# A change to a kernel

A Trainium2 kernel in raw Bass for eight cores. Each change is traced through the code before it is run; then its result is given, and at the end why.

## The inputs

The reference program's inputs, by name, type and shape, before any split over the cores:

~~~text
x: float32 [4, 256, 128]
ctx_1024: float32 [4, 512, 128]
L0_attn_wq: float32 [128, 8, 128]
L0_attn_wk: float32 [128, 8, 128]
L0_attn_wv: float32 [128, 8, 128]
L0_attn_wo: float32 [8, 128, 128]
L0_xattn_cos: float32 [512, 32]
L0_xattn_sin: float32 [512, 32]
L0_xattn_ln_lat_g: float32 [128]
L0_xattn_ln_lat_b: float32 [128]
L0_xattn_ln_ctx_g: float32 [128]
L0_xattn_ln_ctx_b: float32 [128]
L0_xattn_Wq: float32 [128, 1024]
L0_xattn_Wkv: float32 [128, 2048]
L0_xattn_Wo: float32 [1024, 128]
L0_xattn_bo: float32 [128]
L0_ffn_ln1_w: float32 [128]
L0_ffn_ln1_b: float32 [128]
L0_ffn_ln2_w: float32 [128]
L0_ffn_ln2_b: float32 [128]
L0_ffn_Wqkv: float32 [128, 384]
L0_ffn_bqkv: float32 [384]
L0_ffn_Wo: float32 [128, 128]
L0_ffn_bo: float32 [128]
L0_ffn_gate_W: float32 [128, 8]
L0_ffn_fc1_w: float32 [8, 512, 128]
L0_ffn_fc1_b: float32 [8, 512]
L0_ffn_fc2_w: float32 [8, 128, 512]
L0_ffn_fc2_b: float32 [8, 128]
~~~

## The kernel

This version passes the check below. Parts that the changes do not touch are left out, as marked.

~~~python
from collections import namedtuple
from contextlib import ExitStack
import numpy as np
import concourse.bass as bass
from concourse import mybir
F32 = mybir.dt.float32
F32R = mybir.dt.float32r
BF16 = mybir.dt.bfloat16
U32 = mybir.dt.uint32
ALU = mybir.AluOpType
ACT = mybir.ActivationFunctionType
AX = mybir.AxisListType
CORES = 8
P = 128
D = 128
B, S = 4, 256
NT = S // P
SC = 512
CT = SC // P
AH = 8
XH, XD = 16, 64
XQ = XH // 4
XS = 2 * XQ
FH, FD = 16, 8
FG = FH // 4
E, FF = 8, 512
FT = FF // P
EPS = 1e-5
MASKED = -1e30
CLIP_LO, CLIP_HI = float(np.exp(np.float32(-11.0))), float(np.exp(np.float32(11.0)))
C_ID, C_MASK, C_IOTA, C_LOW = 0, P, 3 * P, 3 * P + E
N_CONST = C_LOW + 2
V_CTX, V_LAT, V_LN1, V_LN2, V_BQ, V_BK = 0, 2, 4, 6, 8, 8 + FG
N_VEC = V_BK + FG
W1, W2, WB = 0, FF, 2 * FF
N_EXP = 2 * FF + FT
Norm = namedtuple("Norm", "raw stats eps rstd out stat mv r n")
Norm2 = namedtuple("Norm2", "sum raw stats eps rstd out first stat mv v r")
def wait(eng, sem, n):
    if n > 0:
        eng.wait_ge(sem, n)
def build_program(nc, a, out):
    with ExitStack() as ctx:
        build(nc, ctx, a, out)
def build(nc, ctx, a, out):
    def sb(name, shape, dt=F32):
        return ctx.enter_context(nc.sbuf_tensor(name, shape, dt))
    def sem(name):
        return ctx.enter_context(nc.semaphore(name))
    def sems(text):
        return [sem(n) for n in text.split()]
    PS = ctx.enter_context(nc.psum_tensor("PS", [P, 8, 512], F32))
    def bank(i):
        return PS[:, i, :]
    def mm3(pe, o, w_hi, w_lo, m_hi, m_lo, start=True, stop=True):
        pe.matmul(o, w_hi, m_hi, start=start, stop=False)
        pe.matmul(o, w_hi, m_lo, start=False, stop=False)
        return pe.matmul(o, w_lo, m_hi, start=False, stop=stop)
    def keep_clock(pe, n, o):
        for _ in range(n):
            pe.matmul(o, idle[:, 0:P], idle[:], start=True, stop=True)
# ... lines 62 to 112 left out
    OT = v_sb[:].rearrange("p t (u n) -> p (t u) n", n=S)
# ... lines 114 to 123 left out
    fmx, fden, frd = (sb(n, [P, 2, 4]) for n in ("fmx", "fden", "frd"))
    foT, frT = sb("foT", [P, 2, P]), sb("frT", [P, 2, P])
    gate_w = sb("gate_w", [P, E])
    fc2_b = sb("fc2_b", [E, D])
# ... lines 128 to 144 left out
    LATE = 16 * 8
    def norm_of(name, n):
        return Norm(*(sem(f"{name}_{s}") for s in ("raw", "stats", "eps", "rstd", "out")),
                    sb(f"{name}_stat", [P, n, 6]), sb(f"{name}_mv", [P, n, 2]),
                    sb(f"{name}_r", [P, n]), n)
    def norm2_of(name):
        return Norm2(*(sem(f"{name}_{s}") for s in ("sum", "raw", "stats", "eps", "rstd", "out", "first")),
                     sb(f"{name}_stat", [P, NT, 6]), sb(f"{name}_mv", [P, NT, 2]),
                     sb(f"{name}_v", [P, 2, NT]), sb(f"{name}_r", [P, 2, NT]))
    ln_c, ln_3, ln_o = (norm_of(*x) for x in (("lnc", CT), ("ln3", 1), ("lno", 1)))
    ln_1, ln_2 = norm2_of("ln1"), norm2_of("ln2")
    def ln_stats(dve, ln, src):
        for t in range(ln.n):
            dve.bn_stats(ln.stat[:, t, :], src[:, t, :]).then_inc(ln.raw, 1)
        for t in range(ln.n):
            dve.wait_ge(ln.raw, t + 1)
            dve.bn_aggr(ln.mv[:, t, :], ln.stat[:, t, :]).then_inc(ln.stats, 1)
        dve.wait_ge(ln.stats, ln.n)
        dve.tensor_scalar(ln.r[:], ln.mv[:, :, 1], EPS, None, ALU.add).then_inc(ln.eps, 1)
    def ln_rstd(pool, ln):
        pool.wait_ge(ln.eps, 1)
        pool.tensor_tensor(ln.r[:], ln.r[:], half[:, 0:ln.n], ALU.pow).then_inc(ln.rstd, 1)
    def ln_apply(dve, ln, src, dst):
        dve.wait_ge(ln.rstd, 1)
        for t in range(ln.n):
            dve.tensor_scalar(dst[:, t, :], src[:, t, :], ln.mv[:, t, 0:1], ln.r[:, t:t + 1],
                              ALU.subtract, ALU.mult).then_inc(ln.out, 1)
    def ln2_stats(dve, ln, src):
        for t in range(NT):
            dve.wait_ge(ln.sum, t + 1)
            dve.bn_stats(ln.stat[:, t, :], src[:, t, :]).then_inc(ln.raw, 1)
        for t in range(NT):
            dve.wait_ge(ln.raw, t + 1)
            dve.bn_aggr(ln.mv[:, t, :], ln.stat[:, t, :]).then_inc(ln.stats, 1)
        dve.wait_ge(ln.stats, NT)
        dve.tensor_scalar(ln.v[:, 0, :], ln.mv[:, :, 1], 1.0 + EPS, EPS * EPS, ALU.mult, ALU.add).then_inc(ln.eps, 1)
        dve.tensor_scalar(ln.v[:, 1, :], ln.mv[:, :, 1], EPS, None, ALU.add).then_inc(ln.eps, 1)
    def ln2_rstd(pool, ln, i):
        pool.wait_ge(ln.eps, i + 1)
        pool.tensor_tensor(ln.r[:, i, :], ln.v[:, i, :], half[:, 0:NT], ALU.pow).then_inc(ln.rstd, 1)
    def ln2_apply(dve, ln, i, src, dst, tiles, done):
        dve.wait_ge(ln.rstd, i + 1)
        for t in range(tiles):
            dve.tensor_scalar(dst[:, t, :], src[:, t, :], ln.mv[:, t, 0:1], ln.r[:, i, t:t + 1],
                              ALU.subtract, ALU.mult).then_inc(done, 1)
# ... lines 190 to 199 left out
    f_wq, f_qb, f_lb, f_T, f_act, f_QK, f_V, f_hid, f_std, f_zero, f_vsb, m2_x2b = sems(
        "f_wq f_qb f_lb f_T f_act f_QK f_V f_hid f_std f_zero f_vsb m2_x2b")
    g_S, g_max, g_exp, g_rd, g_R, g_rT, g_PT, g_pTa, g_pTv, g_O, g_oT, g_Y = sems(
        "g_S g_max g_exp g_rd g_R g_rT g_PT g_pTa g_pTv g_O g_oT g_Y")
    d_x3, d_res, d_T, d_nT, d_G, d_gl, d_top, d_ti, d_tf, d_w, d_e, d_one, d_g, d_gT, d_gTs, d_B = sems(
        "d_x3 d_res d_T d_nT d_G d_gl d_top d_ti d_tf d_w d_e d_one d_g d_gT d_gTs d_B")
    e_H, e_gelu, e_Y, e_acc = sems("e_H e_gelu e_Y e_acc")
    KV = [("key", 0, 0), ("key", 0, 1), ("key", 1, 0), ("key", 1, 1), ("value", 0, 0), ("value", 0, 1),
          ("value", 0, 2), ("key", 2, 0), ("value", 0, 3), ("key", 2, 1), ("value", 1, 0), ("value", 1, 1),
          ("key", 3, 0), ("value", 1, 2), ("key", 3, 1), ("value", 1, 3)]
    KV_BANK = [2] * 7 + [7, 0, 1, 2, 0, 7, 0, 2, 5]
    KV_MID = {3: 0, 8: 6, 9: 8}
    KV_END = {3: 1, 4: 2, 5: 3, 6: 4, 7: 5, 8: 7, 9: 9}
    KV_NORM, KV_LATE = range(10, 15), range(15, 16)
    KV_DVE = [j for j, (kind, n, _) in enumerate(KV) if kind == "key" and n >= 2]
    KV_ACT = [j for j in range(len(KV)) if j not in KV_DVE]
    XK, XV = 0, 1024
    XW_CHUNKS = [XK, XK + 512, XV, XV + 512]
    POOL_ROPE = {4: ((0, 0), (0, 1)), 5: ((0, 2),), 6: ((0, 3), (0, 4)), 7: ((0, 5), (1, 0)), 8: ((1, 1),),
                 9: ((1, 2), (1, 3))}
    POOL_XW = {1: 0, 3: 1, 5: 2, 8: 3}
    JOINED = 2
    SUM_ORDER = (0, 2, 1, 3)
    def rotated(n):
        return 2 * SUM_ORDER.index(n) + 2
    def out_bank(n):
        return (7, 2)[n % 2]
    def query_place(n, part):
        return (1 - part, 0) if n == 0 else (1, part * S)
    def kv_columns(j):
        kind, n, part = KV[j]
        return slice(XK + 256 * n + P * part, XK + 256 * n + P * part + P) if kind == "key" else \
            slice(XV + 512 * n, XV + 512 * n + 512)
    IDLE_START, IDLE_ROPE, IDLE_LN2, IDLE_T, IDLE_S, IDLE_LN3 = 5, 6, 10, 3, 6, 8
    QK_BANK = (0, 1, 2, 7)
    def factors_place(g):
        return (7, (g + 1) * P) if g < FG - 1 else (3, 0)
    def xw_step(k):
        return {3: 1, 4: 2, 6: 3}.get(k)
    with nc.Block() as block:
# ... lines 240 to 242 left out
            def aw_part(c):
                sp.dma_start(aw[:, c * 512:(c + 1) * 512], a["a_w"][c]).then_inc(in_aw[c], 16)
            def xw_part(c):
                cs = slice(c * 512, c * 512 + 512)
                sp.dma_start(xw[:, cs], a["x_w"][:, cs]).then_inc(in_xw[c], 16)
            def wvo_part(g):
                sp.dma_start(awvo[:, g], a["a_wvo"][g]).then_inc(in_wvo[g], 16)
# ... lines 250 to 280 left out
        def _(pe):
            QK, CB, SB, PT, YB, WV = 0, 2, 3, 5, 6, 7
            def drained(j):
                if j in KV_DVE:
                    pe.wait_ge(x_kprod, KV_DVE.index(j) + 1)
                else:
                    pe.wait_ge(x_kvout, KV_ACT.index(j) + 1)
# ... lines 288 to 305 left out
            def value_output_weights(g):
                pe.wait_ge(in_wvo[g], 16)
                wait(pe, a_vsb, 2 * g)
                for j in range(4):
                    last = pe.matmul(PS[:, WV, j * P:(j + 1) * P], awvo[:, g, 0, j, :], awvo[:, g, 1, j, :],
                                     start=True, stop=True)
                last.then_inc(a_W, 1)
            pe.wait_ge(p_idle, 1)
            keep_clock(pe, IDLE_START, bank(YB))
            def head_scores(u):
                pe.wait_ge(p_mask, 2)
                pe.wait_ge(a_sum, u + 1)
                wait(pe, a_prob, 2 * u - 2)
                s = PS[:, SB + u % 2, 0:3 * P]
                q, kk = rot[:, u % 2, 0, 0:S], rot[:, u % 2, 0, S:2 * S]
                pe.matmul(s, ident16[:], mask16[:, 0:3, :], start=True, stop=False, skip_group_check=True)
                pe.matmul(s[:, 0:S], q[:, 0:P], kk, start=False, stop=False, skip_group_check=True)
                pe.matmul(s[:, S:3 * P], q[:, P:S], kk[:, P:S], start=False, stop=True,
                          skip_group_check=True).then_inc(a_S, 1)
            def head_values(g, t):
                pe.wait_ge(p_xT, 2)
                pe.wait_ge(a_wvlo, g + 1)
                wait(pe, a_vsb, 2 * g + t)
                ts = slice(t * P, (t + 1) * P)
                mm3(pe, bank(WV), xT_hi[:, ts], xT_lo[:, ts], wvo_hi[:], wvo_lo[:]).then_inc(a_V, 1)
            def head_rows(u):
                pe.wait_ge(in_xT, 16)
                pe.wait_ge(in_aw[u // 2], 16)
                wait(pe, a_rot, u - 1)
                for j in range(2):
                    ws = slice(u * 256 + j * P, u * 256 + j * P + P)
                    last = pe.matmul(PS[:, QK + u % 2, j * S:(j + 1) * S], aw[:, ws], xT[:], start=True, stop=True)
                last.then_inc(a_qk, 1)
            head_rows(0)
            head_rows(1)
            keep_clock(pe, IDLE_ROPE, bank(YB))
            for k in range(1, AH + 4):
                if k == 1:
                    head_scores(0)
                    value_output_weights(0)
                u = k + 1
                if u < AH:
                    head_rows(u)
                if k == 1:
                    pe.wait_ge(ln_c.out, CT)
                    for t in range(CT):
                        last = pe.transpose(PS[:, CB, t * P:(t + 1) * P], ctx_tok[:, t, :], ident)
                    last.then_inc(c_T, 1)
                if k == 4:
                    value_output_weights(1)
                u = k - 3
                if 0 <= u < AH:
                    pe.wait_ge(a_prob, 2 * u + 2)
                    wait(pe, a_pT, u)
                    for j in range(3):
                        last = pe.transpose(PS[:, PT, j * P:(j + 1) * P],
                                            prob[:, u % 2, j * P:(j + 1) * P], ident)
                    last.then_inc(a_PT, 1)
                u = k - 4
                if 0 <= u < AH:
                    pe.wait_ge(a_pT, u + 1)
                    pe.wait_ge(a_vsb, 2 * (u // 4) + 2)
                    hs = slice(u * D, (u + 1) * D)
                    for j, (i, t) in enumerate(((0, 0), (0, 1), (1, 1))):
                        last = pe.matmul(PS[:, YB, i * D:(i + 1) * D], pT[:, u % 2, j * P:(j + 1) * P],
                                         v_sb[:, t, hs], start=(u == 0 and j == 0),
                                         stop=(u == AH - 1 and j > 0), skip_group_check=True)
                    last.then_inc(a_PV, 1)
                if k in (3, 6, 7):
                    head_values(k // 6, k % 6 % 3)
                if k in KV_MID:
                    kv_tile(KV_MID[k])
                u = k - 1
                if 1 <= u < AH:
                    head_scores(u)
                if k == 3:
                    head_values(0, 1)
                if k in KV_END:
                    kv_tile(KV_END[k])
            YB, QB, SB = 0, 1, 3
            for j in KV_NORM:
                kv_tile(j)
            drained(9)
            for t in range(NT):
                pe.wait_ge(ln_1.out, t + 1)
                last = pe.transpose(PS[:, QB, t * P:(t + 1) * P], norm[:, t, :], ident)
            last.then_inc(l_T, 1)
            for j in KV_LATE:
                kv_tile(j)
            def queries(n):
                pe.wait_ge(l_act, 1)
                pe.wait_ge(in_late, LATE)
                wait(pe, x_qT, 2 * n)
                wait(pe, x_rd, n - 2)
                for part in range(2):
                    w = (2 * n + part) * P
                    b, c = query_place(n, part)
                    if (n, part) == (0, 1):
                        drained(13)
                    pe.matmul(PS[:, b, c:c + S], xwq[:, w:w + P], lT[:],
                              start=True, stop=True, skip_group_check=True).then_inc(x_Q, 1)
            def scores(s):
                n, j = s // 2, s % 2
                pe.wait_ge(x_ksum, rotated(n))
                if s == 0:
                    pe.wait_ge(l_res, 1)
                    drained(KV_LATE[0])
                wait(pe, x_exp, 2 * s)
                for c in range(2):
                    ks = slice((2 * j + c) * P, (2 * j + c + 1) * P)
                    for part in range(2):
                        pe.wait_ge(x_qT, 2 * n + 1 + part)
                        for i in range(4):
                            r = slice(32 * i, 32 * i + 32)
                            last = pe.matmul(PS[:, SB + i, c * S:(c + 1) * S], kT[r, n, part, ks],
                                             qS[r, n % 2, part * S:(part + 1) * S], start=(part == 0),
                                             stop=(part == 1), skip_group_check=True)
                last.then_inc(x_S, 1)
            def denominators(n):
                pe.wait_ge(x_ones, 1)
                pe.wait_ge(x_qT, 2 * min(n + 2, XQ - 1) + 2)
                wait(pe, x_rd, n)
                if n < JOINED:
                    pe.wait_ge(x_s1, 2 * n + 2)
                else:
                    pe.wait_ge(x_s2, 4 * n + 2)
                for i in range(4):
                    last = pe.matmul(PS[32 * i:32 * i + 32, QB, 0:S], ones[:], xs[:, n % 2, i, :],
                                     start=True, stop=(n < JOINED), skip_group_check=True)
                if n < JOINED:
                    pass
                elif n < XQ - 1:
                    pe.wait_ge(x_s2, 4 * n + 4)
                    for i in range(4):
                        last = pe.matmul(PS[32 * i:32 * i + 32, QB, 0:S], ones[:], xs_b[:, i, :],
                                         start=False, stop=True, skip_group_check=True)
                else:
                    pe.wait_ge(x_clip, 2 * XS)
                    for c in range(2):
                        for i in range(4):
                            last = pe.matmul(PS[32 * i:32 * i + 32, QB, 0:S], ones[:], xp[:, 1, i, c, :],
                                             start=False, stop=(c == 1), skip_group_check=True)
                last.then_inc(x_D, 1)
            def values(s):
                n, j = s // 2, s % 2
                pe.wait_ge(x_clip, 2 * s + 2)
                pe.wait_ge(x_kvout, len(KV_ACT))
                pe.wait_ge(x_kprod, len(KV_DVE))
                wait(pe, x_on, 2 * n - 2)
                for c in range(2):
                    for part in range(2):
                        for i in range(4):
                            last = pe.matmul(PS[32 * i:32 * i + 32, out_bank(n), part * S:(part + 1) * S],
                                             xv[:, 2 * j + c, 4 * n + i, part, :], xp[:, s % 2, i, c, :],
                                             start=(j == 0 and c == 0 and part == 0), stop=(j == 1 and c == 1),
                                             skip_group_check=True)
                last.then_inc(x_O, 1)
            def outputs(n):
                pe.wait_ge(x_kvout, len(KV_ACT))
                for part in range(2):
                    u = 2 * n + part
                    pe.wait_ge(x_on, u + 1)
                    for t in range(NT):
                        last = pe.matmul(PS[:, YB, t * D:(t + 1) * D], OT[:, u, t * P:(t + 1) * P], x_wo[:, u, :],
                                         start=(u == 0 and t == 0), stop=(u == 2 * XQ - 1), skip_group_check=True)
                last.then_inc(x_Y, 1)
            queries(0)
            for s in range(XS + 1):
                if s < XS:
                    scores(s)
                if s == 0:
                    queries(1)
                if s in (3, 5):
                    denominators((s - 3) // 2)
                if s == XS:
                    denominators(XQ - 1)
                if s > 0:
                    values(s - 1)
                if s % 2 == 0 and s >= 4:
                    outputs(s // 2 - 2)
                if s in (2, 4):
                    queries(s // 2 + 1)
                if s == XS - 2:
                    denominators(XQ - 2)
            outputs(XQ - 1)
            TB, VB, SB, PT, OB, YB = 7, 2, 3, 0, 2, 7
            keep_clock(pe, IDLE_LN2, bank(TB))
            for t in range(NT):
                pe.wait_ge(ln_2.out, t + 1)
                last = pe.transpose(PS[:, TB, t * P:(t + 1) * P], norm[:, t, :], ident)
            last.then_inc(f_T, 1)
            keep_clock(pe, IDLE_T, bank(QK_BANK[0]))
            def group(g):
                pe.wait_ge(f_act, 1)
                pe.wait_ge(f_wq, 1)
                pe.matmul(PS[:, QK_BANK[g], 0:P], f_wqk[:, g * P:(g + 1) * P], fT[:, 0:P], start=True, stop=True)
                pe.matmul(PS[:, QK_BANK[g], P:3 * P], f_wqk[:, (FG + g) * P:(FG + g + 1) * P], fT[:],
                          start=True, stop=True).then_inc(f_QK, 1)
            def group_scores(g, p):
                pe.wait_ge(f_std, g + 1)
                wait(pe, g_exp, 4 * (g - 1) + 2 * p + 2)
                for hh in (2 * p, 2 * p + 1):
                    pe.matmul(PS[:, SB + hh, 0:S], ident16[:], mask16[:, 0:2, :], start=True, stop=False,
                              skip_group_check=True)
                for hh in (2 * p, 2 * p + 1):
                    r = slice(32 * hh, 32 * hh + 32)
                    last = pe.matmul(PS[:, SB + hh, 0:S], f_st[r, g, 0:P], f_st[r, g, P:3 * P],
                                     start=False, stop=True, skip_group_check=True)
                last.then_inc(g_S, 1)
            def group_probs(g, p):
                wait(pe, (g_pTa, g_pTv)[p], g)
                pe.wait_ge(f_std, p + 1)
                pe.wait_ge(g_exp, 4 * g + 2 * p + 2)
                for j in range(4):
                    last = pe.transpose(PS[:, PT + p, j * P:(j + 1) * P],
                                        fs[:, g % 2, 2 * p + j // 2, (j % 2) * P:(j % 2 + 1) * P], ident)
                last.then_inc(g_PT, 1)
            for g in range(FG):
                group(g)
            def group_factors(g):
                pe.wait_ge(f_std, FG)
                pe.wait_ge(g_rd, g + 1)
                for hh in range(4):
                    b, c = factors_place(g)
                    last = pe.matmul(PS[32 * hh:32 * hh + 32, b, c:c + P],
                                     frd[:, g % 2, hh:hh + 1].to_broadcast([P, 32]), ident,
                                     start=(g in (0, FG - 1)), stop=True, skip_group_check=True)
                last.then_inc(g_R, 1)
            def group_outputs(g):
                pe.wait_ge(f_vsb, 1)
                pe.wait_ge(f_std, FG)
                wait(pe, g_oT, g)
                for hh in range(4):
                    pe.wait_ge((g_pTa, g_pTv)[hh // 2], g + 1)
                    for t in range(NT):
                        last = pe.matmul(PS[32 * hh:32 * hh + 32, OB, 0:P], fv[:, t, 4 * g + hh, :],
                                         fpT[:, g % 2, 2 * hh + t, :], start=(t == 0), stop=(t == NT - 1),
                                         skip_group_check=True)
                last.then_inc(g_O, 1)
            for k in range(FG + 3):
                for p in range(2):
                    if k < FG and (k < 2 or p == 1):
                        group_scores(k, p)
                    if k == FG and p == 1:
                        group_outputs(FG - 2)
                    if 0 <= k - 1 < FG:
                        group_probs(k - 1, p)
                if k == 0:
                    keep_clock(pe, IDLE_S, bank(PT))
                if 2 <= k + 1 < FG:
                    group_scores(k + 1, 0)
                if k == 1:
                    pe.wait_ge(f_std, 3)
                    for t in range(NT):
                        last = pe.matmul(PS[:, VB, t * D:(t + 1) * D], fT[:, t * P:(t + 1) * P], f_wv[:],
                                         start=True, stop=True)
                    last.then_inc(f_V, 1)
                g = k - 3
                if 0 <= g < FG:
                    pe.wait_ge(g_oT, g + 1)
                    pe.wait_ge(g_rT, min(g + 2, FG - 1))
                    pe.matmul(PS[:, YB, 0:D], foT[:, g % 2, :], f_wo[:, g, :], start=False,
                              stop=(g == FG - 1), skip_group_check=True).then_inc(g_Y, 1)
                if 0 <= k - 1 < FG:
                    group_factors(k - 1)
                g = k - 2
                if 0 <= g < FG and k != FG:
                    group_outputs(g)
            HB, EB, GB, TB, BB = 0, (2, 3, 7), 4, 5, 6
            keep_clock(pe, IDLE_LN3, bank(TB))
            pe.wait_ge(ln_3.out, 1)
            pe.transpose(PS[:, TB, 0:P], n3[:, 0, :], ident).then_inc(d_T, 1)
            keep_clock(pe, IDLE_T, bank(HB))
            pe.wait_ge(d_nT, 1)
            pe.wait_ge(in_ex, 16 * E)
            for k in range(E + 1):
                if k < E:
                    wait(pe, e_gelu, FT * (k - 1))
                    for f in range(FT):
                        last = pe.matmul(PS[:, HB + k % 2, f * P:(f + 1) * P],
                                         experts[:, k, W1 + f * P:W1 + (f + 1) * P], nT[:], start=True, stop=True)
                    last.then_inc(e_H, 1)
                if k == 0:
                    pe.matmul(PS[:, GB, 0:E], nT[:], gate_w[:], start=True, stop=True).then_inc(d_G, 1)
                if k == 2:
                    pe.wait_ge(d_g, 3)
                    pe.transpose(PS[0:E, TB, 0:P], gates[:], ident).then_inc(d_gT, 1)
                e = k - 1
                if e >= 0:
                    if e >= 3:
                        pe.wait_ge(e_acc, e - 1)
                    for f in range(FT):
                        pe.wait_ge(e_gelu, FT * e + f + 1)
                        last = pe.matmul(PS[:, EB[e % 3], 0:D], hT[:, e % 2, f, :],
                                         experts[:, e, W2 + f * D:W2 + (f + 1) * D],
                                         start=(f == 0), stop=(f == FT - 1))
                    last.then_inc(e_Y, 1)
                if k == 2:
                    pe.wait_ge(d_gTs, 1)
                    pe.matmul(PS[:, BB, 0:D], gT[:], fc2_b[:], start=True, stop=True).then_inc(d_B, 1)
        @block.scalar
        def _(act):
            act.wait_ge(p_half, 1)
            act.activation(warm[:], half[:], ACT.Exp).then_inc(p_warm, 1)
            act.dma_start(vec[:], a["vec"]).then_inc(in_vec, 16)
            def high_xw(c):
                cs = slice(XW_CHUNKS[c], XW_CHUNKS[c] + 512)
                act.wait_ge(in_xw[XW_CHUNKS[c] // 512], 16)
                act.copy(xw_hi[:, cs], xw[:, cs]).then_inc(x_whi, 1)
            act.wait_ge(in_const, 16)
            act.copy(ident16[:], ident).then_inc(p_mask, 1)
            for j in (0, 2):
                last = act.copy(mask16[:, j:j + 2, :].rearrange("p a b -> p (a b)"),
                                const[:, C_MASK:C_MASK + 2 * P])
            last.then_inc(p_mask, 1)
            def kv_out(j):
                kind, n, st = KV[j]
                if j in KV_DVE:
                    return
                act.wait_ge(x_kv, j + 1)
                if kind == "key":
                    act.copy(kT[:, n, st, :], bank(KV_BANK[j])).then_inc(x_kvout, 1)
                else:
                    act.copy(xv[:, st, 8 * n:8 * n + 8, :, :],
                             bank(KV_BANK[j]).rearrange("p (h a d) -> p h a d", h=8, a=2)).then_inc(x_kvout, 1)
            CB, SB, PT, WV = 2, 3, 5, 7
            def high_wvo(g):
                act.wait_ge(a_W, g + 1)
                act.copy(wvo_hi[:], bank(WV)).then_inc(a_wvhi, 1)
            def value_copy(g, t):
                act.wait_ge(a_V, 2 * g + t + 1)
                act.copy(v_sb[:, t, g * 512:(g + 1) * 512], bank(WV)).then_inc(a_vsb, 1)
            high_xw(0)
            act.wait_ge(c_off, 1)
            for t in range(CT):
                act.activation(ctx_tok[:, t, :], ctx_tok[:, t, :], ACT.Identity, bias=c_shift[:, t:t + 1],
                               scale=ln_c.r[:, t:t + 1]).then_inc(ln_c.out, 1)
            for k in range(2, AH + 3):
                u = k - 2
                if 0 <= u < AH:
                    act.wait_ge(a_max, u + 1)
                    for i in range(2):
                        cols = slice(S * i, S + P * i)
                        act.activation(PS[:, SB + u % 2, cols], PS[:, SB + u % 2, cols], ACT.Exp,
                                       bias=nmax[:, u % 2, i:i + 1], accum_out=den[:, u % 2, i:i + 1])\
                           .then_inc(a_exp, 1)
                u = k - 3
                if 0 <= u < AH:
                    act.wait_ge(a_PT, u + 1)
                    wait(act, a_PV, u - 1)
                    act.copy(pT[:, u % 2, :], PS[:, PT, 0:3 * P]).then_inc(a_pT, 1)
                if k == 4:
                    high_wvo(1)
                if k in (3, 6, 7):
                    value_copy(k // 6, k % 6 % 3)
                if k == 2:
                    high_wvo(0)
                    act.wait_ge(c_T, 1)
                    act.wait_ge(in_vec, 16)
                    act.activation(cT[:], bank(CB), ACT.Identity, bias=vec[:, V_CTX + 1:V_CTX + 2],
                                   scale=vec[:, V_CTX:V_CTX + 1]).then_inc(c_act, 1)
                    act.wait_ge(c_act, 1)
                    act.copy(cT_hi[:], cT[:]).then_inc(c_hi, 1)
                if k in KV_MID:
                    kv_out(KV_MID[k])
                if k == 3:
                    value_copy(0, 1)
                if k in KV_END:
                    kv_out(KV_END[k])
                if xw_step(k) is not None:
                    high_xw(xw_step(k))
            QB, SB = 1, 3
            for j in KV_NORM:
                kv_out(j)
            def queries_copy(n, parts):
                act.wait_ge(x_Q, 2 * n + parts.stop)
                wait(act, x_S, 2 * n - 2)
                w = (parts.stop - parts.start) * S
                b, c = query_place(n, parts.start)
                act.copy(qS[:, n % 2, parts.start * S:parts.stop * S], PS[:, b, c:c + w])\
                    .then_inc(x_qT, parts.stop - parts.start)
            act.wait_ge(l_T, 1)
            act.activation(lT[:], PS[:, QB, 0:S], ACT.Identity, bias=vec[:, V_LAT + 1:V_LAT + 2],
                           scale=vec[:, V_LAT:V_LAT + 1]).then_inc(l_act, 1)
            for j in KV_LATE:
                kv_out(j)
            queries_copy(0, slice(0, 1))
            queries_copy(0, slice(1, 2))
            for s in range(XS):
                for m in range(2):
                    act.wait_ge(x_S, s + 1)
                    wait(act, x_O, s - 1)
                    if s >= 2:
                        act.wait_ge(x_s2, 2 * (s - 2) + m + 1)
                    act.activation(xp[:, s % 2, 2 * m:2 * m + 2, :, :].rearrange("p i c n -> p (i c n)"),
                                   PS[:, SB + 2 * m:SB + 2 * m + 2, :].rearrange("p a n -> p (a n)"),
                                   ACT.Exp, scale=XD ** -0.5).then_inc(x_exp, 1)
                if s == 0:
                    queries_copy(1, slice(0, 2))
                if s in (2, 4):
                    queries_copy(s // 2 + 1, slice(0, 2))
            TB, SB, PT, OB = 7, 3, 0, 2
            act.wait_ge(f_T, 1)
            act.activation(fT[:], PS[:, TB, 0:S], ACT.Identity, bias=vec[:, V_LN1 + 1:V_LN1 + 2],
                           scale=vec[:, V_LN1:V_LN1 + 1]).then_inc(f_act, 1)
            def high(g):
                act.wait_ge(f_lb, 2)
                act.wait_ge(f_QK, g + 1)
                for j, cols in enumerate((slice(0, P), slice(P, 3 * P))):
                    act.activation(f_hi[:, g, cols], PS[:, QK_BANK[g], cols], ACT.Identity,
                                   bias=low_bias[:, j, g:g + 1], scale=const[:, C_LOW + j:C_LOW + j + 1])\
                       .then_inc(f_hid, 1)
            for g in range(FG - 1):
                high(g)
            for k in range(FG + 1):
                for p in range(2):
                    if k < FG:
                        for hh in (2 * p, 2 * p + 1):
                            act.wait_ge(g_max, 2 * k + p + 1)
                            wait(act, g_PT, 2 * (k - 1))
                            wait(act, g_rd, k - 1)
                            act.activation(fs[:, k % 2, hh, :], PS[:, SB + hh, 0:S], ACT.Exp,
                                           bias=fmx[:, k % 2, hh:hh + 1], accum_out=fden[:, k % 2, hh:hh + 1])\
                               .then_inc(g_exp, 1)
                    g = k - 1
                    if p == 0 and 0 <= g < FG:
                        act.wait_ge(g_PT, 2 * g + 1)
                        wait(act, g_O, g - 1)
                        act.copy(fpT[:, g % 2, 0:4, :].rearrange("p a b -> p (a b)"), bank(PT)).then_inc(g_pTa, 1)
                if k == 0:
                    high(FG - 1)
                g = k - 1
                if 0 <= g < FG:
                    b, c = factors_place(g)
                    act.wait_ge(g_R, g + 1)
                    wait(act, g_oT, g - 1)
                    act.copy(frT[:, g % 2, :], PS[:, b, c:c + P]).then_inc(g_rT, 1)
            act.activation(warm[:], half[:], ACT.Gelu).then_inc(p_warm, 1)
            HB, TB = 0, 5
            act.wait_ge(d_T, 1)
            act.activation(nT[:], PS[:, TB, 0:P], ACT.Identity, bias=vec[:, V_LN2 + 1:V_LN2 + 2],
                           scale=vec[:, V_LN2:V_LN2 + 1]).then_inc(d_nT, 1)
            for e in range(E):
                wait(act, e_Y, e - 1)
                act.wait_ge(e_H, e + 1)
                for f in range(FT):
                    act.activation(hT[:, e % 2, f, :], PS[:, HB + e % 2, f * P:(f + 1) * P], ACT.Gelu,
                                   bias=experts[:, e, WB + f:WB + f + 1]).then_inc(e_gelu, 1)
                if e == 1:
                    act.wait_ge(d_gT, 1)
                    act.copy(gT[:], PS[0:E, TB, 0:P]).then_inc(d_gTs, 1)
        @block.vector
        def _(dve):
            dve.wait_ge(in_xT, 16)
            dve.tensor_copy(xT_hi[:], xT[:]).then_inc(p_xT, 1)
            dve.wait_ge(p_xT, 1)
            dve.tensor_tensor(xT_lo[:], xT[:], xT_hi[:].bitcast(F32), ALU.subtract).then_inc(p_xT, 1)
            QK, SB, YB, WV = 0, 3, 6, 7
            def key_products(n, part):
                j = KV.index(("key", n, part))
                dve.wait_ge(x_kv, j + 1)
                dve.wait_ge(in_cs, 32)
                raw = bank(KV_BANK[j])
                dve.tensor_tensor(kT[:, n, part, :], raw, x_cos[:], ALU.mult)
                wait(dve, x_ksum, rotated(2) - 1 + part if n > 2 else 0)
                dve.tensor_tensor(k_t2[:, part, :], raw, x_sin[:], ALU.mult).then_inc(x_kprod, 1)
            for k in range(AH + 3):
                u = k - 2
                if 0 <= u < AH:
                    dve.wait_ge(a_S, u + 1)
                    s = bank(SB + u % 2)
                    dve.tensor_reduce(nmax[:, u % 2, 0:1], s[:, 0:S], AX.X, ALU.max, negate=True)
                    dve.tensor_reduce(nmax[:, u % 2, 1:2], s[:, S:3 * P], AX.X, ALU.max, negate=True)\
                       .then_inc(a_max, 1)
                if k == 3:
                    dve.wait_ge(c_hi, 1)
                    dve.tensor_tensor(cT_lo[:], cT[:], cT_hi[:].bitcast(F32), ALU.subtract).then_inc(c_lo, 1)
                u = k
                if u < AH:
                    dve.wait_ge(a_qk, u + 1)
                    dve.wait_ge(in_rope, 16)
                    wait(dve, a_S, u - 1)
                    raw = bank(QK + u % 2)
                    both = "p (w n) -> p w n"
                    dve.tensor_tensor(rot[:, u % 2, 0, :].rearrange(both, w=2), raw.rearrange(both, w=2),
                                      a_rope[:, 0, :].unsqueeze(1).to_broadcast([P, 2, S]), ALU.mult)
                    for r in range(2):
                        to, fr = slice(64 * r, 64 * r + 64), slice(64 - 64 * r, 128 - 64 * r)
                        last = dve.tensor_tensor(rot[to, u % 2, 1, :].rearrange(both, w=2),
                                                 raw[fr, :].rearrange(both, w=2),
                                                 a_rope[fr, 1, :].unsqueeze(1).to_broadcast([64, 2, S]), ALU.mult)
                    last.then_inc(a_rot, 1)
                if k == 0:
                    dve.wait_ge(in_ctx, 16)
                    ln_stats(dve, ln_c, ctx_tok)
                    dve.tensor_scalar(c_mean[:], ln_c.mv[:, :, 0], -1.0, None, ALU.mult).then_inc(c_neg, 1)
                if k == AH + 1:
                    key_products(2, 0)
                u = k - 2
                if 0 <= u < AH:
                    dve.wait_ge(a_exp, 2 * u + 2)
                    dve.reciprocal(rden[:, u % 2, :], den[:, u % 2, :]).then_inc(a_rden, 1)
                    dve.wait_ge(a_rden, u + 1)
                    wait(dve, a_PT, u - 1)
                    for i in range(2):
                        cols = slice(S * i, S + P * i)
                        dve.tensor_scalar(prob[:, u % 2, cols], PS[:, SB + u % 2, cols], rden[:, u % 2, i:i + 1],
                                          None, ALU.mult).then_inc(a_prob, 1)
                if k in (2, 4):
                    dve.wait_ge(a_wvhi, k // 4 + 1)
                    dve.tensor_tensor(wvo_lo[:], bank(WV), wvo_hi[:].bitcast(F32), ALU.subtract).then_inc(a_wvlo, 1)
                if k == AH + 2:
                    key_products(2, 1)
            dve.wait_ge(a_PV, AH)
            dve.wait_ge(in_xtok, 16)
            total = PS[:, YB, 0:NT * D].rearrange("p (t d) -> p t d", t=NT)
            for t in range(NT):
                dve.tensor_tensor(total[:, t, :], total[:, t, :], x_tok[:, t, :], ALU.add).then_inc(ln_1.sum, 1)
            ln2_stats(dve, ln_1, total)
            ln2_apply(dve, ln_1, 0, total, norm, NT, ln_1.out)
            dve.tensor_copy(resid[:], total).then_inc(l_res, 1)
            YB, QB = 0, 1
            for part in range(2):
                key_products(3, part)
            def clip(s, m):
                dve.wait_ge(x_exp, 2 * s + m + 1)
                p = xp[:, s % 2, 2 * m:2 * m + 2, :, :].rearrange("p i c n -> p (i c n)")
                dve.tensor_scalar(p, p, CLIP_LO, CLIP_HI, ALU.max, ALU.min).then_inc(x_clip, 1)
            def normalise(n, pieces):
                dve.wait_ge(x_D, n + 1)
                dve.reciprocal(xrd[:], PS[:, QB, 0:S]).then_inc(x_rd, 1)
                dve.wait_ge(x_rd, n + 1)
                dve.wait_ge(x_O, 2 * n + 2)
                w = 2 // pieces
                for part in range(0, 2, w):
                    dve.tensor_tensor(OT[:, 2 * n + part:2 * n + part + w, :],
                                      PS[:, out_bank(n), part * S:(part + w) * S]
                                      .rearrange("p (w n) -> p w n", w=w),
                                      xrd[:].unsqueeze(1).to_broadcast([P, w, S]), ALU.mult).then_inc(x_on, w)
            for s in range(XS):
                if s % 2 == 1 and s >= 3:
                    normalise((s - 3) // 2, 1)
                for m in range(2):
                    clip(s, m)
                if s == XS - 4:
                    ln2_apply(dve, ln_1, 1, resid, x1, NT, ln_1.first)
            normalise(XQ - 1, 2)
            dve.wait_ge(x_Y, XQ)
            dve.wait_ge(m_x1b, 1)
            for t in range(NT):
                dve.tensor_tensor(resid[:, t, :], PS[:, YB, t * D:(t + 1) * D], x1[:, t, :], ALU.add)\
                   .then_inc(ln_2.sum, 1)
            ln2_stats(dve, ln_2, resid)
            ln2_apply(dve, ln_2, 0, resid, norm, NT, ln_2.out)
            ln2_apply(dve, ln_2, 1, resid, x2, 1, ln_2.first)
            SB, PT, VB, OB, YB = 3, 0, 2, 2, 7
            def stack(g):
                dve.wait_ge(f_qb, 2)
                dve.wait_ge(f_hid, 2 * g + 2)
                for j, cols in enumerate((slice(0, P), slice(P, 3 * P))):
                    last = dve.scalar_tensor_tensor(f_st[:, g, cols], PS[:, QK_BANK[g], cols],
                                                    qk_bias[:, j, g:g + 1], f_hi[:, g, cols].bitcast(F32),
                                                    ALU.add, ALU.subtract)
                last.then_inc(f_std, 1)
            def group_max(g, p):
                hs = slice(2 * p, 2 * p + 2)
                dve.wait_ge(g_S, 2 * g + p + 1)
                dve.tensor_reduce(fmx[:, g % 2, hs], PS[:, SB + 2 * p:SB + 2 * p + 2, 0:S], AX.X, ALU.max,
                                  negate=True).then_inc(g_max, 1)
            def group_factors(g):
                dve.wait_ge(g_exp, 4 * g + 4)
                wait(dve, g_R, g - 1)
                dve.reciprocal(frd[:, g % 2, :], fden[:, g % 2, :]).then_inc(g_rd, 1)
            def group_scale(g):
                dve.wait_ge(g_O, g + 1)
                dve.wait_ge(g_rT, g + 1)
                wait(dve, g_Y, g - 1)
                dve.tensor_tensor(foT[:, g % 2, :], PS[:, OB, 0:P], frT[:, g % 2, :], ALU.mult).then_inc(g_oT, 1)
            def group_copy(g):
                dve.wait_ge(g_PT, 2 * g + 2)
                wait(dve, g_O, g - 1)
                dve.tensor_copy(fpT[:, g % 2, 4:8, :].rearrange("p a b -> p (a b)"), bank(PT + 1)).then_inc(g_pTv, 1)
            def values():
                dve.wait_ge(f_V, 1)
                dve.wait_ge(f_zero, 1)
                dve.tensor_tensor(fv[:, :, :, 0:FD],
                                  PS[:, VB, 0:S].rearrange("p (t h d) -> p t h d", t=NT, d=FD),
                                  rows[:, 2, :].rearrange("p (h d) -> p h d", d=FD).unsqueeze(1)
                                  .to_broadcast([P, NT, FH, FD]), ALU.add).then_inc(f_vsb, 1)
            stack(0)
            stack(1)
            for k in range(FG + 2):
                if k < FG:
                    group_max(k, 0)
                if 0 <= k - 1 < FG:
                    group_factors(k - 1)
                if k < FG:
                    group_max(k, 1)
                if k in (0, 1):
                    stack(k + 2)
                if k == 1:
                    values()
                if k == FG:
                    group_scale(k - 2)
                if 0 <= k - 1 < FG:
                    group_copy(k - 1)
                if 0 <= k - 2 < FG and k != FG:
                    group_scale(k - 2)
            dve.wait_ge(g_Y, FG)
            dve.wait_ge(m2_x2b, 1)
            dve.tensor_tensor(x3[:, 0, :], PS[:, YB, 0:D], resid[:, 0, :], ALU.add).then_inc(d_x3, 1)
            dve.wait_ge(d_x3, 1)
            ln_stats(dve, ln_3, x3)
            ln_apply(dve, ln_3, x3, n3)
            GB, BB, EB = 4, 6, (2, 3, 7)
            dve.wait_ge(d_G, 1)
            dve.tensor_copy(gl[:], PS[:, GB, 0:E]).then_inc(d_gl, 1)
            dve.wait_ge(d_gl, 1)
            dve.max(out=top[:], in_=gl[:]).then_inc(d_top, 1)
            dve.wait_ge(d_top, 1)
            dve.tensor_tensor(gw[:, 0:1], top[:, 1:2], top[:, 0:1], ALU.subtract).then_inc(d_w, 1)
            dve.max_index(out=topi[:], in_max=top[:], in_values=gl[:]).then_inc(d_ti, 1)
            dve.wait_ge(d_ti, 1)
            dve.tensor_copy(topf[:], topi[:, 0:2]).then_inc(d_tf, 1)
            dve.wait_ge(d_e, 1)
            dve.tensor_scalar(gw[:, 3:4], gw[:, 1:2], 1.0, None, ALU.add).then_inc(d_w, 1)
            dve.wait_ge(d_w, 2)
            dve.reciprocal(gw[:, 2:3], gw[:, 3:4]).then_inc(d_w, 1)
            dve.wait_ge(d_w, 3)
            dve.tensor_tensor(gw[:, 3:4], gw[:, 1:2], gw[:, 2:3], ALU.mult).then_inc(d_w, 1)
            dve.wait_ge(d_w, 4)
            dve.wait_ge(d_tf, 1)
            for i, g in enumerate((g1, g2)):
                dve.tensor_scalar(g[:], const[:, C_IOTA:C_IOTA + E], topf[:, i:i + 1], gw[:, 2 + i:3 + i],
                                  ALU.is_equal, ALU.mult).then_inc(d_g, 1)
            dve.wait_ge(d_g, 2)
            dve.tensor_tensor(gates[:], g1[:], g2[:], ALU.add).then_inc(d_g, 1)
# ... lines 943 to 954 left out
        def _(pool):
# ... lines 956 to 969 left out
            def key_sums(n, which, term):
                if which == 0:
                    pool.tensor_tensor(kT[:, n, 1, :], kT[:, n, 1, :], term[:, 0, :], ALU.add).then_inc(x_ksum, 1)
                else:
                    pool.tensor_tensor(kT[:, n, 0, :], kT[:, n, 0, :], term[:, 1, :], ALU.subtract)\
                        .then_inc(x_ksum, 1)
# ... lines 976 to 1007 left out
            for s in range(XS - 1):
# ... lines 1009 to 1011 left out
                for m in range(2):
# ... lines 1013 to 1016 left out
                    pool.tensor_tensor(to, xp[:, s % 2, hs, 0, :], xp[:, s % 2, hs, 1, :], ALU.add).then_inc(x_s2, 1)
                if j == 1 and n < JOINED:
                    for m in range(2):
                        hs = slice(2 * m, 2 * m + 2)
# ... lines 1021 to 1063 left out
def kernel(**x):
# ... lines 1065 to 1067 left out
    def tiles(v):
        return v.reshape(-1, P, v.shape[-1]).transpose(1, 0, 2)
    wqk = np.concatenate([x["L0_attn_wq"], x["L0_attn_wk"]], 2).reshape(D, 4, 512).transpose(1, 0, 2)
    wkv = x["L0_xattn_Wkv"]
    def halves(w):
        return w.reshape(D, XQ, 4, 2, XD // 2).transpose(0, 1, 3, 2, 4).reshape(D, XH * XD)
# ... lines 1074 to 1083 left out
    shared = {
        "x_cos": np.tile(x["L0_xattn_cos"].T, (4, 1)),
        "x_sin": np.tile(x["L0_xattn_sin"].T, (4, 1)),
# ... lines 1087 to 1106 left out
    for core in range(CORES):
# ... lines 1108 to 1119 left out
    a = {k: nc.dram_tensor("in_" + k, v.shape, mybir.dt.from_np(v.dtype), kind="ExternalInput").ap()
         for k, v in maps[0].items()}
    out = nc.dram_tensor("out_dram", (P, D), F32, kind="ExternalOutput").ap()
# ... lines 1123 to 1127 left out
~~~

## The check

Each version is built for the chip and then run in the instruction-level simulator with its race detector on. The run must end, and the outputs must be finite and agree with the reference within bounds. A version can fail by a data race, a semaphore race, a deadlock, NaN or inf, wrong values, a read of memory that it has not written, or a refusal by the build. The simulator fills memory that was never written with NaN and refuses most reads of bytes that still belong to an earlier tile. The race detector takes semaphore waits and drains, with what follows from them, as order. Queue order serves between TensorE's matmuls and transposes, except in the row-tile case below; on another engine it does not order a compute instruction's write after an earlier compute instruction's read, whatever the distance. It also counts as data races, when nothing orders them, two engines on one PSUM bank and 32-partition quadrant, reads included; two matmuls from different row tiles of one tiling mode into one bank and quadrant; and two Pool instructions in which different Q7 cores both read or both write the same 16 partitions, the cores being counted from each operand's start partition. A wait on an engine's compute instruction covers its earlier compute instructions. Most reads of SBUF or PSUM bytes last written under another tensor's name are refused, padding included.

## Change 1, to the kernel above

~~~diff
--- before.py
+++ after.py
@@ -715,6 +715,11 @@
                     act.activation(f_hi[:, g, cols], PS[:, QK_BANK[g], cols], ACT.Identity,
                                    bias=low_bias[:, j, g:g + 1], scale=const[:, C_LOW + j:C_LOW + j + 1])\
                        .then_inc(f_hid, 1)
+            def factors_copy(g):
+                b, c = factors_place(g)
+                act.wait_ge(g_R, g + 1)
+                wait(act, g_oT, g - 1)
+                act.copy(frT[:, g % 2, :], PS[:, b, c:c + P]).then_inc(g_rT, 1)
             for g in range(FG - 1):
                 high(g)
             for k in range(FG + 1):
@@ -727,6 +732,8 @@
                             act.activation(fs[:, k % 2, hh, :], PS[:, SB + hh, 0:S], ACT.Exp,
                                            bias=fmx[:, k % 2, hh:hh + 1], accum_out=fden[:, k % 2, hh:hh + 1])\
                                .then_inc(g_exp, 1)
+                    if p == 0 and 0 <= k - 2 < FG - 1:
+                        factors_copy(k - 2)
                     g = k - 1
                     if p == 0 and 0 <= g < FG:
                         act.wait_ge(g_PT, 2 * g + 1)
@@ -734,12 +741,8 @@
                         act.copy(fpT[:, g % 2, 0:4, :].rearrange("p a b -> p (a b)"), bank(PT)).then_inc(g_pTa, 1)
                 if k == 0:
                     high(FG - 1)
-                g = k - 1
-                if 0 <= g < FG:
-                    b, c = factors_place(g)
-                    act.wait_ge(g_R, g + 1)
-                    wait(act, g_oT, g - 1)
-                    act.copy(frT[:, g % 2, :], PS[:, b, c:c + P]).then_inc(g_rT, 1)
+                if k == FG:
+                    factors_copy(FG - 1)
             act.activation(warm[:], half[:], ACT.Gelu).then_inc(p_warm, 1)
             HB, TB = 0, 5
             act.wait_ge(d_T, 1)
~~~

### Trace

1. The diff, hunk by hunk.
 - Hunk 1 adds `factors_copy(g)` on ScalarE: waits `g_R` g+1 and `g_oT` g-1, reads PSUM `factors_place(g)`, writes `frT[:, g % 2, :]`, increments `g_rT`.
 - Hunk 2 calls `factors_copy(k - 2)` at p == 0 for k = 2, 3, 4, after the two p = 0 Exps of group k (for k = 2 and 3) and before the `fpT` copy of group k-1.
 - Hunk 3 removes the copy of group k-1 at the end of each trip k = 1..4 and leaves only `factors_copy(3)` at the end of k = 4.

2. Places and counts. FG = 4. `factors_place` gives g=0 (7, 128), g=1 (7, 256), g=2 (7, 384), g=3 (3, 0). The ScalarE order becomes:
 - k=1: Exps to `g_exp` 6, `fpT` copy 0, Exps to 8.
 - k=2: Exps p=0 to 10, copy 0, `fpT` copy 1, Exps p=1 to 12.
 - k=3: Exps to 14, copy 1, `fpT` copy 2, Exps to 16.
 - k=4: copy 2, `fpT` copy 3, copy 3.
 `g_rT` still rises 1, 2, 3, 4 in group order. Before the change, copy 0 stood between `g_exp` 8 and 10.

3. Does each group still get copied exactly once? The calls give 0, 1, 2 by `0 <= k - 2 < FG - 1`, and 3 by `if k == FG`. The waits inside are the same two as in the removed block, so no semaphore total changes.

4. Can the later copies close a cycle? TensorE order:
 - k=1 ends with scores(2,0), the value matmul and factors(0).
 - k=2: probs(1,0), scores(2,1), probs(1,1), scores(3,0), factors(1), outputs(0).
 - k=3: probs(2,0), scores(3,1), probs(2,1), the Y matmul of g=0, factors(2), outputs(1).
 The Y matmul of g=0 needs `g_oT` 1 and `g_rT` min(2, 3) = 2. Copy 1 needs the Exps of (3, 0), thus `g_max` 7, thus `g_S` 7 from scores(3,0) in TensorE's k=2. It also sits behind VectorE's `group_scale(0)`, which needs `g_O` 1 from outputs(0) and `g_rT` 1 from copy 0. Copy 0 needs `g_R` 1 from TensorE's k=1 and stands behind the first Exps of group 2, whose `g_max` 5 needs scores(2,0), in TensorE's k=1 too. All of this lies before the Y matmul, so that trip moves on.

5. The last trips. TensorE k=4: probs(3,0) needs `g_pTa` 3, given at ScalarE's k=3 after `g_PT` 5 and `g_O` 1. outputs(2) needs `g_oT` 2, from `group_scale(1)`, which needs `g_O` 2 and `g_rT` 2; both are available. The Y matmul of g=1 needs `g_rT` 3: copy 2 waits `g_R` 3 (factors(2), TensorE k=3) and `g_oT` 1. factors(3) needs `g_rd` 4, whose reciprocal needs `g_exp` 16 and `g_R` 2. Copy 3 waits `g_R` 4 and `g_oT` 2. VectorE's `group_scale(2)` wants `g_O` 3, `g_rT` 3, `g_Y` 1. `g_Y` 1 comes in TensorE's k=3. Every producer stands earlier, so no deadlock is found.

6. Is `frT` safe as a two-slot buffer? Copy 2 rewrites slot 0, read by `group_scale(0)`, and waits `g_oT` 1. Copy 3 rewrites slot 1 behind `g_oT` 2. Both reads are covered by these waits.

7. Which order did the old position give that no named wait gave? The copy reads PSUM bank 7 on all four quadrants while TensorE keeps writing other columns of bank 7. The Trainium skill's page on PSUM says a TensorE write and a ScalarE read in one bank and quadrant collide even on disjoint columns, and asks for a guard by bank. So every later bank 7 write has to be ordered against each copy.
 - Y of g=0 waits `g_rT` 2: copies 0 and 1 are finished.
 - factors(2) follows that matmul on TensorE, so copies 0 and 1 are finished for it as well.
 - Y of g=1 waits `g_rT` 3: copy 2 is finished.
 - factors(1) writes (7, 256) with no `g_rT` wait of its own. This one needs tracing.

8. What orders factors(1) after copy 0? Its own waits are `pe.wait_ge(f_std, FG)` and `pe.wait_ge(g_rd, g + 1)` with g = 1.
 - `f_std` 4 comes from `stack(3)` in VectorE's k=1; it depends on `f_hid` and never on `g_rT`.
 - `g_rd` 2 comes from VectorE's `group_factors(1)` at k=2, which waits `g_exp` 8; its `g_R` wait is for 0 and vanishes. VectorE's first wait on `g_rT` is in `group_scale(0)`, later in the same trip.
 - `g_exp` 8 precedes copy 0 in both versions.

9. The earlier TensorE waits of k=2 also count.
 - probs(1,0): `g_pTa` 1 (ScalarE k=1) and `g_exp` 6.
 - scores(2,1): `g_exp` 4 + 2 + 2 = 8.
 - probs(1,1): `g_pTv` 1 and `g_exp` 8. VectorE's `group_copy(0)` behind `g_pTv` 1 is at its k=1.
 - scores(3,0): `wait(pe, g_exp, 4 * (g - 1) + 2 * p + 2)` = 10.
 The last is the strongest. In the old order copy 0 preceded `g_exp` 9 and 10 on ScalarE, so a wait for 10 covered it. In the new order `g_exp` 10 is the instruction just before copy 0. The wait covers ScalarE's compute instructions up to that Exp only, not copy 0.

10. Could the order run the other way, factors(1) before copy 0? Copy 0 waits `g_R` 1, given by factors(0). ScalarE's k=2 Exps wait `g_max` 5, `g_PT` 2 and `g_rd` 1. `g_max` 5 needs scores(2,0), in TensorE's k=1. None reaches factors(1), which is `g_R` 2. Hence the ScalarE read of bank 7 columns 128..255 and the TensorE write of columns 256..383 are unordered in both directions, on the same bank and every quadrant.

11. Do the remaining neighbours add anything? factors(3) goes to bank 3 and stays behind `g_exp` 16 through `g_rd` 4, so the Exps that read bank 3 are covered. The operands of the moved copy are unchanged: PSUM fp32 in, SBUF out, legal for ScalarE. Values would be intact if timing kept the accesses apart, since columns are disjoint and factors(1) uses `start=False`.

12. Weighing. No deadlock, no semaphore ambiguity and no unwritten read was found. One fault stands: factors(1) on TensorE against copy 0 on ScalarE in bank 7, whose only order was the `g_exp` 10 wait, now passed before the copy. The missing order holds on every schedule. The forecast is a reported data race as a PSUM bank conflict.

Verdict before the run: it fails with a data race (chance of passing: 4 in 100).

### Result

The version failed with a data race.

~~~text
PsumBankConflict: PSUM bank conflict (core 0): PE WRITE(PS) and the earlier Activation READ(PS) both use PSUM bank 7, partitions 0-31, and nothing orders them: the earlier instruction is Activation instruction #100 and engine PE is only synchronized with Activation instructions through #99.
Prior Instruction I-1420 : ACT TensorCopy wait:S[g_R]>=1 out=[dt.float32@frT_set:[[256, 128], [1, 128]]] in=[dt.float32@PS_set+3712:[[4096, 128], [1, 128]]]  update:S[g_rT]++1
Current Instruction I-948 :  PE Matmult wait:S[g_rd]>=2 out=[dt.float32@PS_set+3840:[[4096, 32], [1, 128]]] in=[dt.float32@const_set:[[394, 128], [1, 128]], dt.float32@frd_set+4:[[8, 128], [0, 32]]] start_tensor_calc=False stop_tensor_calc=True tile_size=(128, 32) tile_position=(0, 0) 
~~~

## Trying a fix

Step 8 found it. `PS_set+3712` is bank 7, column 128, copy 0 (Activation #100); `PS_set+3840` is column 256, factors(1). TensorE's order reaches only #99, the tenth `g_exp`. Its `group_factors(g)` must wait for `g_rT` g, the count that copy g-1 gives.

~~~diff
--- before.py
+++ after.py
@@ -526,4 +526,5 @@
                 pe.wait_ge(f_std, FG)
                 pe.wait_ge(g_rd, g + 1)
+                wait(pe, g_rT, g)
                 for hh in range(4):
                     b, c = factors_place(g)
~~~

Before factors(1) TensorE waits for `g_rT` 1, so copy 0 has finished. Copy 0 needs `g_R` 1 and the first Exps of group 2, whose producers stand before factors(1), so no cycle appears. For factors(2) and factors(3) the counts 2 and 3 are already waited for by the Y matmuls of groups 0 and 1. No total changes. The remaining risk is a hidden conflict elsewhere, which the recount of banks 3 and 7 did not show. Chance of passing: 95 in 100.

The patched version passed the check.

The run confirms that the wait for copy 0 closes the race, with no deadlock and no second fault; the patched version was not run on a chip. The patch cures the fault and keeps all the moved copies. Only for g = 1 does the new line add order: it gives up the overlap of factors(1), and of outputs(0) queued behind it, with copy 0. For g = 0 it vanishes, and counts 2 and 3 were already waited for.

## Why change 1 failed

Two engines may not use one PSUM bank and 32-partition quadrant without order between them. The check states this, and the Trainium skill's PSUM page states it even for disjoint columns. Before the change, TensorE's wait for `g_exp` 10 in `group_scores(3, 0)` covered the copy, which stood ahead of those Exps.

A chip is exposed too. If the accesses overlap, the page gives `PSUM_COLLISION` and wrong data in the read.

The trace in hindsight. The trace's forecast was right. Step 9 decided it, by showing that the wait for ten Exps stops one instruction short of the moved copy. Step 8 had excluded `g_rd` and `f_std` as guards, and step 10 excluded the opposite order.

The patched version keeps the moved copies and adds only the wait. Its pass agrees with steps 4 and 5 on the absence of a deadlock, with step 6 on the reuse of `frT`, and with step 7 on the guards of copies 1 and 2.

To carry over. When a PSUM read is moved later on its engine past an instruction whose semaphore another engine waits for, recount that wait. Any later access by the other engine to the same bank and quadrant, a read or a write and even in disjoint columns, needs a wait that still covers the read.
